# A change to a kernel

A Trainium2 kernel in raw Bass. Each change is traced through the code before it is run; then its result is given, and at the end why.

## The inputs

From the reference program:

~~~python
kernel_name = 'mk_seq_preln_d1_jaxref_r4_43890f'
_drawn_inputs = setup_inputs
def setup_inputs(seed: int=0):
    np.random.seed(seed)
    _w = jnp.asarray
    def _L0_attn_setup():
        import jax, jax.numpy as jnp
        import numpy as np
        HEADS = 32
        key = jax.random.key(seed)
        ks = jax.random.split(key, 5)
        H = 1024
        B, S = (2, 512)
        w_scale = 1.0 / np.sqrt(H)
        return {'x': jax.random.normal(ks[0], (B, S, H), dtype=jnp.float32), 'attn_qkvw': jax.random.normal(ks[1], (H, 3 * H), dtype=jnp.float32) * w_scale, 'attn_qkvb': jax.random.normal(ks[2], (3 * H,), dtype=jnp.float32) * 0.02, 'attn_ow': jax.random.normal(ks[3], (H, H), dtype=jnp.float32) * w_scale, 'attn_ob': jax.random.normal(ks[4], (H,), dtype=jnp.float32) * 0.02}
    _L0_attn_in = _L0_attn_setup()
    def _L0_ffn_setup():
        import jax, jax.numpy as jnp
        import numpy as np
        D = 1024
        F = 2752
        B, S = (4, 512)
        key = jax.random.key(seed)
        k_x, k_g, k_u, k_d = jax.random.split(key, 4)
        scale = 0.02
        return {'x': jax.random.normal(k_x, (B, S, D), dtype=jnp.float32), 'W_gate': jax.random.normal(k_g, (F, D), dtype=jnp.float32) * scale, 'W_up': jax.random.normal(k_u, (F, D), dtype=jnp.float32) * scale, 'W_down': jax.random.normal(k_d, (D, F), dtype=jnp.float32) * scale}
    _L0_ffn_in = _L0_ffn_setup()
    _d = {'L0_attn_x': _L0_attn_in['x'], 'L0_attn_attn_qkvw': _L0_attn_in['attn_qkvw'], 'L0_attn_attn_qkvb': _L0_attn_in['attn_qkvb'], 'L0_attn_attn_ow': _L0_attn_in['attn_ow'], 'L0_attn_attn_ob': _L0_attn_in['attn_ob'], 'L0_ffn_W_gate': _L0_ffn_in['W_gate'], 'L0_ffn_W_up': _L0_ffn_in['W_up'], 'L0_ffn_W_down': _L0_ffn_in['W_down']}
    _x0 = _d['L0_attn_x']
    _d['L0_attn_x'] = jax.random.normal(jax.random.fold_in(jax.random.key(seed), 1), (2, 1024, 1024), dtype=_x0.dtype)
    del _x0
    return _d
def setup_inputs(seed=0):
    import zlib
    import numpy as np
    out = dict(_drawn_inputs(seed))
    spreads = {}
    factors = {'L0_attn_attn_qkvb': 2.756, 'L0_attn_attn_ob': 2.815}
    for name, (base, spread) in spreads.items():
        noise = np.random.default_rng([zlib.crc32(name.encode()), seed]).standard_normal(out[name].shape)
        drawn = base * np.exp(spread * noise) if base else spread * noise
        out[name] = jnp.asarray(drawn.astype(out[name].dtype))
    for name, factor in factors.items():
        out[name] = (out[name] * factor).astype(out[name].dtype)
    return out
~~~

## The kernel

This version passes the check below. Parts that the changes do not touch are left out, as marked.

~~~python
import concourse.bass as bass
from concourse import mybir
from contextlib import ExitStack
B, S, H, HEADS, HD, F = 2, 1024, 1024, 32, 32, 2752
P = 128
KT = H // P
TT = S // P
NF = (F + P - 1) // P
FL = F - (NF - 1) * P
GH = 8
NG = HEADS // GH
ALL = B * HEADS
VW = 66
NPU = 5
LAG = 3
LEAD = 48
PACE = 3
AHEAD = 11
EPS = 1e-5
SCALE = HD ** -0.5
POOL_PL = (1, 4, 7, 10, 13)
NU = NF - 1
CH = NF // 2
DP = TT // 2 * B
AHEAD_G = 5
RING = 7
NW = 3 * NG
FIRST = [(0,), (1,), (2, 3), (4, 5), (6, 7)]
PARTS = [[(0, 0)], [(1, 1), (0, 1), (0, 0)], [(1, 1), (0, 1)], [(0, 1), (0, 0)], [(1, 1), (0, 1), (0, 0), (1, 0)], [(1, 0)], [(1, 1)]]
TAKEN = [0, 2, 4, 6, 8, 9, 10, 11, 11]
PLACE = [(0, 1, 2, 3, 4, 5, 6), (1, 2, 4, 0, 3, 6, 5)]
def schedule():
    steps, made, later, clock = [], {}, [], [0]
    def step(*s):
        steps.append(s)
        made[s] = clock[0]
    def defer(units, *s):
        later.append([units, s])
    follow = {}
    def due():
        clock[0] += 1
        for d in later:
            d[0] -= 1
        for d in [d for d in later if d[0] <= 0]:
            later.remove(d)
            step(*d[1])
            for units, s in follow.get(d[1][0], lambda *a: ())(*d[1][1:]):
                defer(units, *s)
    def until(*s):
        while s not in made:
            due()
# ... lines 52 to 68 left out
    def paired(n, i):
        for m in (2 * i, 2 * i + 1):
            for g in range(2):
                step("tr", n, m, g)
        step("e", n, i)
    def transposed(n, t):
        for g in range(2):
            step("tr", n, t, g)
            step("trh", n, t, g)
            step("trl", n, t, g)
    def norm(i):
        step("norm", i)
        for t in FIRST[i]:
            if t + 4 < TT:
                step("xload", t + 4)
    loads = [0]
    def loaded(i):
        while loads[0] <= min(i, B * NW - 1):
            n = loads[0]
            if n:
                until("wlo", n - 1, 3)
            step("wload", n)
            for q in range(4):
                defer(5 + (4 if n > 2 else 1) * q, "whi", n, q)
            loads[0] += 1
    groups = []
    def bank(rest=1):
        while len(groups) >= 2 and clock[0] < made.get(groups[-2], clock[0]) + rest:
            yield None
    def past(g):
        while g >= 2 and ("ctx", GH * (g - 1) - 1, TT - 1, 1) not in made:
            yield None
    def v_group(g):
        loaded(3 * g + 1)
        until("wlo", 3 * g, 3)
        yield from past(g)
        for t in range(TT):
            yield from v_tile(g, t)
        loaded(3 * g + 2)
    def v_tile(g, t):
        yield from bank()
        for k in range(KT):
            step("v", g, t, k)
            if k == KT - 1:
                groups.append(("vl", g, t))
                defer(2, "vh", g, t)
            yield 1.5
# ... lines 116 to 148 left out
    def turned(t):
        while ("nready", 1, t) not in made:
            yield None
        for g in range(2):
            yield from bank(2)
            step("tr", 1, t, g)
            groups.append(("trl", 1, t, g))
            defer(1, "trh", 1, t, g)
            yield 2
        if t + 5 < TT:
            defer(2, "nload", 1, t + 5)
    def second_batch():
        defer(5, "nload", 1, 4)
        yield from turned(2)
        loaded(NW + 1)
        yield from past(NG)
        for t in range(TT):
            yield from v_tile(NG, t)
            if t + 3 < TT:
                yield from turned(t + 3)
        loaded(NW + 2)
        yield from qk_chunk(KT, 0)
        yield from qk_chunk(KT, 1)
# ... lines 172 to 225 left out
    def background():
        for b in range(B):
            if b:
                yield from second_batch()
            for c in range(1, KT):
                if c % 2 == 0:
                    yield from v_group(NG * b + c // 2)
                yield from qk_chunk(KT * b + c, 0)
                yield from qk_chunk(KT * b + c, 1)
        yield from project(0)
    def run(steps_of):
        for _ in steps_of:
            due()
    def load_stack(j):
        if j < ALL:
            while ("qk", j // 4, 1, 1, KT - 1) not in made:
                more()
            for what in range(2):
                for half in range(2):
                    until("qkst", j // 4, what, half)
            step("stack", j)
    def scores(j, t, half):
        step("a", j, t, half)
        if t == TT - 1 and half == 1:
            step("mm", j)
            defer(2, "mrow", j)
# ... lines 252 to 281 left out
    def target(s):
        for (s0, w0), (s1, w1) in zip(marks, marks[1:]):
            if s <= s1:
                return w0 + (w1 - w0) * (s - s0) / (s1 - s0)
        return 1e9
    bg, spent = background(), 0
    def more():
        nonlocal spent
        w = next(bg)
        if w is None:
            due()
        else:
            spent += w
        return w
    def fill(s):
        nonlocal spent
        most = spent + 6
        while spent < min(target(s) + 4, most):
            w = next(bg, None)
            if w is None:
                break
            spent += w
# ... lines 304 to 314 left out
    def context(j, t, half):
        if t == 0 and half == 0:
            while ("v", j // GH, TT - 1, KT - 1) not in made:
                more()
            until("vl", j // GH, TT - 1)
        step("ctx", j, t, half)
        if t == TT - 1:
            step("u", j, half)
            if half == 1:
                defer(2, "ust", j)
                if j % 4 == 3:
                    sums.append(j // 4)
    def inverse(c):
        until("ust", 4 * c + 3)
        step("zin", c)
        defer(6 if c < B * KT - 1 else 4, "zinv", c)
# ... lines 331 to 378 left out
def products(u):
    return 3 if u % NF == NU else 7
def operands(u):
    return 2 if u % NF == NU else 7
def feed_forward(step):
# ... lines 384 to 386 left out
    follow = {}
    def then(u, q, *steps):
        follow.setdefault((u, q), []).extend(steps)
    for m in range(3, 7):
# ... lines 391 to 395 left out
        if i < 3:
            then(2 + 2 * i, 5, ("nload", 3, 2 * i + 2), ("nload", 3, 2 * i + 3))
    for m, at_, hi, lo in ((0, (NU - 1, 1), (NU - 1, 3), (NU - 1, 4)), (1, (NU - 1, 2), (NU - 1, 4), (NU - 1, 5)),
                           (2, (NU - 1, 4), (NU - 1, 6), (NU, 0)), (3, (NU, 0), (NU, 0), (NU, 0)), (4, (NU, 1), (NF, 0), (NF, 0)),
                           (5, (NU, 1), (NF, 1), (NF, 2)), (6, (NU, 2), (NF, 1), (NF, 1))):
        then(*at_, ("bload", 1, m))
        then(*hi, ("bhi", 1, m))
        then(*lo, ("blo", 1, m))
    late = B * NF
    for v in range(2):
        then(late - 5, 2 * v, ("hin", v))
        then(late - 4, 2 * v, ("hsp", v))
    for f, at_ in enumerate([(late - 2, 1)] * 4 + [(late - 2, 2)] * 4 + [(late - 2, 4)] * 3):
        then(*at_, ("tload", f))
    for f, at_ in enumerate([(late - 2, q) for q in (3, 3, 4, 4, 5, 5, 6, 6)] + [(late - 1, 0), (late - 1, 0), (late - 1, 1)]):
        then(*at_, ("tsp", f))
# ... lines 412 to 448 left out
    down(step)
def down(step):
    visits = 7 * DP
    step("hin", 2)
    for v in range(visits):
        q, j = divmod(v, DP)
        if v + 2 < visits:
            step("hsp", v + 2)
        if q < 6:
            for f in range(TAKEN[j], TAKEN[j + 1]):
                step("tload", CH * (q + 1) + f)
                if len(PARTS[q + 1]) > 1:
                    step("tadd", CH * (q + 1) + f)
            for f in range(TAKEN[j - 1], TAKEN[j]) if j else ():
                step("tsp", CH * (q + 1) + f)
        for block in {2: "x", 4: "zu", 5: "y"}.get(q, ""):
            step("yin", block, j)
            step("yadd", block, j)
        step("y", v)
        if q == 4 and j:
            step("out", "z", j - 1)
        if q == 5:
            step("out", *("yx"[0], j - 1) if j else ("z", DP - 1))
            if j > 1:
                step("out", "x", j - 2)
        if q == 6:
            step("out", *[("x", DP - 2), ("x", DP - 1)][j] if j < 2 else ("u", j - 2))
            if j == 0:
                step("out", "y", DP - 1)
        if v + 3 < visits:
            step("hin", v + 3)
    for j in range(DP - 2, DP):
        step("out", "u", j)
def of_v(g, t):
    return g * TT + t + 1
def of_qk(c, what, half):
    return (c * 2 + what) * 2 + half + 1
def of_tile(j, t, half):
    return (j * TT + t) * 2 + half + 1
def of_split(i):
    return 4 * (i + 1)
def of_part(c, half):
    return 2 * c + half + 1
def of_tr(n, t, g):
    return (n * TT + t) * 2 + g + 1
def of_norm(n, t):
    return n * TT + t + 1
def of_rstd(n, i=0):
    return i + 1 if n == 0 else len(FIRST) + n
def of_o(n, half):
    return 2 * n + half + 1
def of_product(u, q):
    return u // NF * (7 * NU + 3) + u % NF * 7 + q + 1
def of_operand(u, q):
    return u // NF * (7 * NU + 2) + u % NF * 7 + q + 1
def of_sum(u, n):
    return u // NF * (7 * NU + 2) + u % NF * 7 + n + 1
def of_weights(u, n):
    return u // NF * 4 * NU + u % NF * 4 + n + 1
def of_hidden(u, half):
    return 2 * u + (half if u % NF < NU else 1 - half) + 1
def of_block(b, m):
    return 2 * (7 * b + m + 1)
def of_block_of(b, q):
    return of_block(b, PLACE[b].index(q))
def of_down(q, j, n=0):
    return (0, 0, DP, 2 * DP, 4 * DP, 5 * DP, 6 * DP)[q] + (2 * j + n if q == 3 else j) + 1
def of_combined(m):
    q, f = divmod(m, CH)
    return sum(CH * (len(p) - 1) for p in PARTS[:q]) + (f + 1) * (len(PARTS[q]) - 1)
def of_y_part(block, j):
    return {"x": j, "z": DP + 2 * j, "u": DP + 2 * j + 1, "y": 3 * DP + j}[block] + 1
def of_pair(n, i):
    return 4 * (4 * (n - 2) + i + 1)
def on_pool(n):
    return n % 16 in POOL_PL and n // 16 < ALL - 1
def pool_lows(n):
    heads = min(n // 16, ALL - 1)
    return heads * len(POOL_PL) + (sum(m < n % 16 for m in POOL_PL) if heads < ALL - 1 else 0)
class Line:
    def __init__(self, engine, sems):
        self.engine, self.sems, self.passed = engine, sems, {}
    def wait_ge(self, name, n):
        if n > self.passed.get(name, 0):
            self.passed[name] = n
            self.engine.wait_ge(self.sems[name], n)
SEMS = ["d_const", "d_w", "g_wh", "v_wl", "p_tr", "a_xh", "v_xl", "v_st", "v_var", "a_sd", "v_rq", "v_n", "d_s", "v_ss",
# ... lines 536 to 542 left out
def program(nc, x, wqkv, bqkv, wo, bo, wgu, wt, wd, ident, out):
    f32, f32r = mybir.dt.float32, mybir.dt.float32r
    ALU, ACT, AX = mybir.AluOpType, mybir.ActivationFunctionType, mybir.AxisListType
    ctx = ExitStack()
    with ctx:
        s = {name: ctx.enter_context(nc.semaphore(name)) for name in SEMS}
        ps = [ctx.enter_context(nc.psum_tensor(f"ps{i}", [P, 512], f32)) for i in range(8)]
        def sb(name, shape, dt=f32):
            return ctx.enter_context(nc.sbuf_tensor(name, shape, dt))
        base = -(-nc.sbuf_base // 32) * 32
# ... lines 553 to 564 left out
        def at(name, kb, shape, dt=f32, start=None):
            return nc.alloc_sbuf_tensor_at(name, shape, dt, offset=(zone if start is None else start) + int(1024 * kb))
# ... lines 567 to 588 left out
        xr = [at(f"xr{i}", (145, 149, 44)[i], [P, H]) for i in range(3)]
        oraw = [at(f"oraw{i}", (32, 16)[i], [P, KT, 256]) for i in range(2)]
        bo_b = at("bo_b", 141, [P, H])
        eb = at("eb", 48, [P, 7, 4, P])
        bq = [(72, None), (88, None), (104, None)] + [(16 * i, base) for i in range(4)]
        bh = [at(f"bh{q}", kb, [P, 4, 512], f32r, start) for q, (kb, start) in enumerate(bq)]
        bl = [at(f"bl{q}", kb + 8, [P, 4, 512], f32r, start) for q, (kb, start) in enumerate(bq)]
        braw = [at(f"braw{q}", kb + 8, [P, 4, 512], f32, start) for q, (kb, start) in enumerate(bq)]
        whole = [at(f"whole{q}", kb, [P, 4, 512]) for q, kb in enumerate((80, 96, 112, 120, 128, 48, 56))]
# ... lines 598 to 606 left out
        tl = [at(f"tl{i}", kb + 2, [P, 512], f32r, start) for i, (kb, start) in enumerate(tq)]
        traw = [at(f"traw{i}", kb + 2, [P, 512], f32, start) for i, (kb, start) in enumerate(tq)]
        tt = [[at(f"tt{i}_{n}", kb, [P, 512], f32, start) for n, (kb, start) in enumerate(places)]
              for i, places in enumerate([[(56, base), (58, base), (60, base)], [(62, base), (128, None), (130, None)]])]
        sh = [at(f"sh{i}", (48, 59, 136)[i], [P, CH, P], f32r) for i in range(3)]
        sl_ = [at(f"sl{i}", (53.5, 64.5, 141.5)[i], [P, CH, P], f32r) for i in range(3)]
        sraw = [at(f"sraw{i}", (53.5, 64.5, 141.5)[i], [P, CH, P]) for i in range(3)]
        blocks = {n: [at(f"block_{n}{j}", kb + 2 * j, [P, 512]) for j in range(DP)] for n, kb in zip("xuyz", (72, 0, 16, 32))}
        yb = [at(f"yb{i}", (70, 132, 134, 153)[i], [P, 512]) for i in range(4)]
        def internal(name, shape):
            return nc.dram_tensor(name, shape, f32, kind="Internal").ap()
        q_d = internal("q_d", (2, B * H, S))
# ... lines 619 to 621 left out
        r_d = internal("r_d", (ALL, S))
        n_d = internal("n_d", (2, B * H, S))
        y_d = internal("y_d", (B, S, H))
        b_d = internal("b_d", (P, 7, 4, 512))
        a_d = internal("a_d", (B, 7, P, CH, S // 2))
        plan = schedule()
        def halves(half):
            return slice(512 * half, 512 * half + 512)
        def tile_of(t):
            return slice(P * t, P * t + P)
        def tile_at(m):
            return 4 * (m % 2) + m // 2
        def tr_bank(n, t, g):
            return ps[4 * (n - 2) + 2 * (t % 2) + g]
        def last_use(u, q):
            return of_product(u, q if u % NF < NU else q + 1)
        split_order = [(u, q) for u in range(B * NF) for q in range(operands(u))]
        def ring_free(n):
            return last_use(*split_order[n - RING]) if n >= RING else 0
        def bank_read(n):
            b, r = divmod(n, 7 * NU + 3)
            u, q = b * NF + min(r // 7, NU), r - 7 * min(r // 7, NU)
            if q == 0:
                return "a_x", u + 1
            return "v_po", of_sum(u, q - 1 if q < 3 or u % NF == NU else q)
        def gu_operand(u, q):
            raw, (s0, s1) = graw[u % 2], gs[u % 2]
            if u % NF == NU:
                return raw[:, 0, 4 * q:4 * q + 4, :]
            return (raw[:, 0, 0:4, :], s1[:, :, :], raw[:, 1, 0:4, :], s0[:, :, :], raw[:, 1, 4:8, :], raw[:, 0, 4:8, :], s1[:, :, :])[q]
        def block_raw(b, m):
            return (braw if b else whole)[PLACE[b][m]]
        def parts_of(n, i):
            return [eb[:, q, :, :] if n == 3 else whole[q][:, :, tile_of(i)] for q in range(7)]
        def block_free(b, q):
            return of_product(NF * b - 2, q) if q in (1, 2, 4) else of_product(NF * b - 1, {0: 0, 3: 1, 6: 1, 5: 2}[q])
        def slice_free(m):
            u = B * NF - 1
            return of_product(u - 1, (1, 1, 1, 1, 2, 2, 2, 2, 4, 4, 4)[m]) if m < CH else of_product(u, 2)
        def slice_loads(m):
            return sum(len(PARTS[q]) for q in range(m // CH % 2, m // CH + 1, 2))
        def slice_temps(m):
            return tt[(m - CH) % 2]
        def down_read(v):
            q, j = divmod(v, DP)
            return ("v_dp", of_down(q, j, 1)) if q else ("a_dx", j + 1)
        def pe_program(e):
            pe = Line(e, s)
            freed, groups = {}, 0
            a_free, scored = [("v_mx", 0), ("v_mx", 0)], 0
            def product3(dst, ah, al, bh, bl, k, last):
                e.matmul(dst, ah, bh, start=(k == 0), stop=False)
                e.matmul(dst, al, bh, start=False, stop=False)
                return e.matmul(dst, ah, bl, start=False, stop=last)
            for what, *at_ in plan:
                if what == "tr":
# ... lines 678 to 689 left out
                    else:
                        bk, src = tr_bank(n, t, g), turn[n][t]
                        if t >= 2:
                            pe.wait_ge("a_e", of_pair(n, t // 2 - 1))
                            pe.wait_ge("v_e", of_pair(n, t // 2 - 1))
                        elif n == 2:
                            pe.wait_ge("a_ph", of_tile(ALL - 1, TT - 1, 1))
# ... lines 697 to 774 left out
                elif what == "o":
                    n, half, k = at_
                    sl, z = n % 3, halves(half)
                    if k == 0:
                        nb = groups % 2
                        groups += 1
                        pe.wait_ge(f"d_ct{sl}", 32 * (n // 3 + 1))
                        pe.wait_ge("v_ol", 8 * (half + 1))
                        pe.wait_ge(*freed[nb])
# ... lines 784 to 787 left out
                elif what == "g":
# ... lines 789 to 791 left out
                    if n >= 4:
                        pe.wait_ge(*bank_read(n - 4))
                    else:
                        pe.wait_ge("a_e", of_pair(2, 3))
                        pe.wait_ge("v_e", of_pair(2, 3))
                    if u % NF < NU:
                        terms = [(q, q)]
                    else:
                        terms = [[(0, 0)], [(0, 3), (1, 6)], [(1, 5)]][q]
                    for i, (w, x_) in enumerate(terms):
                        r = of_operand(u, w)
                        pe.wait_ge("v_gl", r)
                        pe.wait_ge("v_bl", of_block_of(b, x_))
                        sl = (r - 1) % RING
                        for k in range(4):
                            m = product3(bk[:, :], gh[sl][:, k, :], gl[sl][:, k, :], bh[x_][:, k, :], bl[x_][:, k, :], 4 * i + k,
                                         4 * i + k == 4 * len(terms) - 1)
                    m.then_inc(s["p_g"], 1)
                elif what == "y":
                    v, = at_
                    q, j = divmod(v, DP)
                    bk = ps[v % 8]
                    if v >= 8:
                        pe.wait_ge(*down_read(v - 8))
                    elif v < 4:
                        for n in range(1, 5):
                            pe.wait_ge(*bank_read(of_product(B * NF - 1, 2) - n))
                    else:
                        pe.wait_ge("a_e", of_pair(3, 3))
                        pe.wait_ge("v_e", of_pair(3, 3))
                    pe.wait_ge("v_sl", v + 1)
                    for f in range(CH):
# ... lines 824 to 828 left out
        def act_program(e):
            act = Line(e, s)
            for what, *at_ in plan:
# ... lines 832 to 891 left out
                elif what == "ohi":
# ... lines 893 to 896 left out
                    act.wait_ge("p_v", of_v(B * NG - 1, TT - 1))
                    e.activation(xh[:, k, z], oraw[i % 2][:, k, :], ACT.Copy).then_inc(s["a_oh"], 1)
                elif what == "e":
                    n, i = at_
                    part = parts_of(n, i)
                    if n == 3:
                        act.wait_ge("v_bl", of_block(0, 6))
                        act.wait_ge("d_bs", 16 * i)
                    for q, m, g in ((0, 0, 0), (5, 0, 1), (2, 1, 0), (6, 1, 1)):
                        act.wait_ge("p_tr", of_tr(n, 2 * i + m, g))
                        src = tr_bank(n, m, g)[:, :].rearrange("p (k c) -> p k c", k=4)
                        e.activation(part[q], src, ACT.Copy).then_inc(s["a_e"], 1)
                elif what == "bhi":
                    b, m = at_
                    q = PLACE[b][m]
                    if b:
                        act.wait_ge(f"d_b{q}", 16)
                        act.wait_ge("p_g", block_free(b, q))
                    else:
                        act.wait_ge("v_e", of_pair(2, 3))
                        act.wait_ge("p_o", of_o(B * TT - 1, 1) if q >= 3 else 0)
                    for i in range(2):
                        z = slice(2 * i, 2 * i + 2)
                        e.activation(bh[q][:, z, :], block_raw(b, m)[:, z, :], ACT.Copy).then_inc(s["a_bh"], 1)
                elif what == "gsp":
                    u, q = at_
# ... lines 923 to 949 left out
                elif what == "hsp":
                    v, = at_
                    act.wait_ge(f"d_h{v % 3}", 16 * (v // 3 + 1))
                    e.activation(sh[v % 3][:, :, :], sraw[v % 3][:, :, :], ACT.Copy).then_inc(s["a_sh"], 1)
                elif what == "tsp":
                    m, = at_
                    a = m % (2 * CH)
                    act.wait_ge(f"d_t{a}", 16 * slice_loads(m))
                    if len(PARTS[m // CH]) > 1:
                        act.wait_ge("g_t", of_combined(m))
                    e.activation(th[a][:, :], traw[a][:, :], ACT.Copy).then_inc(s["a_th"], 1)
                elif what == "y":
                    v, = at_
                    if v < DP:
                        act.wait_ge("p_y", v + 1)
                        act.wait_ge("v_bl", of_block(1, 6))
                        e.activation(blocks["x"][v][:, :], ps[v % 8][:, :], ACT.Copy).then_inc(s["a_dx"], 1)
        def dve_program(e):
            dve = Line(e, s)
            stat = 0
            def reciprocal_root(n, z, i=0):
                nonlocal stat
                v, sd, r, u, q = *(rs[:, i, z] for i in range(4)), rq[:, n, z]
                e.tensor_scalar(v, mv[:, n, z, 1], EPS, None, ALU.add).then_inc(s["v_var"], 1)
                dve.wait_ge("a_sd", of_rstd(n, i))
                e.reciprocal(r, sd).then_inc(s["v_st"], 1)
# ... lines 976 to 984 left out
            for what, *at_ in plan:
# ... lines 986 to 1090 left out
                elif what == "cl":
# ... lines 1092 to 1095 left out
                    bias = bqkv_c[:, 2 * KT + c % KT:2 * KT + c % KT + 1]
                    e.scalar_tensor_tensor(cl[i][:, :], ca[i][:, :], bias, ch[i][:, :], ALU.add, ALU.subtract).then_inc(s["v_cl"], 1)
                elif what == "olo":
                    i, n = at_
                    k, z = slice(2 * n, 2 * n + 2), slice(256 * i, 256 * i + 256)
                    dve.wait_ge("a_oh", i * 4 + n + 1)
                    e.tensor_tensor(xl[:, k, z], oraw[i % 2][:, k, :], xh[:, k, z], ALU.subtract).then_inc(s["v_ol"], 1)
                elif what == "osum":
                    n, half = at_
                    z = halves(half)
                    dve.wait_ge("p_o", of_o(n, half))
                    dve.wait_ge("g_xr", n + 1)
                    e.tensor_tensor(xr[n % 3][:, z], ps[6 + bank_of["o", n, half]][:, :], xr[n % 3][:, z], ALU.add).then_inc(s["v_o"], 1)
                elif what == "e":
                    n, i = at_
                    first = of_pair(n, i) - 4
                    b12, b21, b22 = (tr_bank(n, m, g)[:, :].rearrange("p (k c) -> p k c", k=4) for m, g in ((1, 0), (0, 1), (1, 1)))
                    part = parts_of(n, i)
                    dve.wait_ge("d_bs", 16 * i if n == 3 else 0)
                    dve.wait_ge("p_tr", of_tr(n, 2 * i + 1, 1))
                    dve.wait_ge("a_e", first + 3)
                    e.tensor_tensor(part[3], b12, part[0], ALU.subtract).then_inc(s["v_e"], 1)
                    dve.wait_ge("a_e", first + 4)
                    e.tensor_tensor(part[2], b22, part[2], ALU.subtract).then_inc(s["v_e"], 1)
                    dve.wait_ge("v_e", first + 1)
                    e.tensor_tensor(part[1], b22, part[3], ALU.subtract).then_inc(s["v_e"], 1)
                    dve.wait_ge("v_e", first + 3)
                    e.scalar_tensor_tensor(part[4], b21, -1.0, part[1], ALU.mult, ALU.add).then_inc(s["v_e"], 1)
                elif what == "blo":
                    b, m = at_
                    q = PLACE[b][m]
                    for i in range(2):
                        z = slice(2 * i, 2 * i + 2)
                        dve.wait_ge("a_bh", of_block(b, m) - 1 + i)
                        e.tensor_tensor(bl[q][:, z, :], block_raw(b, m)[:, z, :], bh[q][:, z, :], ALU.subtract).then_inc(s["v_bl"], 1)
                elif what == "gsp":
                    u, q = at_
                    n = of_operand(u, q) - 1
                    dve.wait_ge("a_gh", n + 1)
                    e.tensor_tensor(gl[n % RING][:, :, :], gu_operand(u, q), gh[n % RING][:, :, :], ALU.subtract).then_inc(s["v_gl"], 1)
                elif what == "g":
                    u, q = at_
# ... lines 1138 to 1140 left out
                    bk = ps[(n - 1) % 4]
                    dve.wait_ge("p_g", n)
                    if u % NF == NU:
                        dve.wait_ge("a_x", u + 1)
# ... lines 1145 to 1185 left out
                elif what == "hsp":
                    v, = at_
                    dve.wait_ge("a_sh", v + 1)
                    e.tensor_tensor(sl_[v % 3][:, :, :], sraw[v % 3][:, :, :], sh[v % 3][:, :, :], ALU.subtract).then_inc(s["v_sl"], 1)
                elif what == "tsp":
                    m, = at_
                    a = m % (2 * CH)
                    dve.wait_ge("a_th", m + 1)
                    e.tensor_tensor(tl[a][:, :], traw[a][:, :], th[a][:, :], ALU.subtract).then_inc(s["v_tl"], 1)
                elif what == "y":
                    v, = at_
                    q, j = divmod(v, DP)
                    if q == 0:
                        continue
                    bk = ps[v % 8]
                    x_, u_, y_, z_ = (blocks[n][j] for n in "xuyz")
                    dve.wait_ge("p_y", v + 1)
                    if q == 1:
                        dve.wait_ge("a_dx", j + 1)
                        e.tensor_tensor(u_[:, :], bk[:, :], x_[:, :], ALU.add).then_inc(s["v_dp"], 1)
                    elif q == 2:
                        dve.wait_ge("v_dp", of_down(1, j))
# ... lines 1208 to 1214 left out
                    elif q == 5:
                        dve.wait_ge("g_y", of_y_part("x", j))
                        e.tensor_tensor(x_[:, :], bk[:, :], x_[:, :], ALU.add).then_inc(s["v_dp"], 1)
                    else:
                        dve.wait_ge("g_y", of_y_part("u", j))
# ... lines 1220 to 1299 left out
                        e.tensor_tensor(traw[a][:, :], traw[a][:, :], slice_temps(m)[n - 1][:, :], op).then_inc(s["g_t"], 1)
# ... lines 1301 to 1307 left out
        def sp_program(e):
            sp = Line(e, s)
            def copy(dst, src, name):
                dst, src = (a.bitcast(f32) if a.dtype == f32r else a for a in (dst, src))
                e.dma_start(dst, src).then_inc(s[name], 16)
            for what, *at_ in plan:
# ... lines 1314 to 1457 left out
                    copy(y_d[b, tile_of(t), :], xr[n % 3][:, :], f"d_ys{n % 3}")
                elif what == "bst":
                    n, i = at_
                    sp.wait_ge("a_e", of_pair(n, i))
                    sp.wait_ge("v_e", of_pair(n, i))
                    copy(b_d[:, :, :, tile_of(i)], eb[:, :, :, :], "d_bs")
                elif what == "bload":
                    b, m = at_
                    sp.wait_ge("d_bs", 16 * 4)
                    q = PLACE[b][m]
                    sp.wait_ge("p_g", block_free(b, q))
                    copy(braw[q][:, :, :], b_d[:, q, :, :], f"d_b{q}")
                elif what == "gin":
                    u, = at_
                    if u >= 2:
                        sp.wait_ge("v_gl", of_operand(u - 2, operands(u - 2) - 1))
# ... lines 1474 to 1492 left out
                elif what == "hin":
                    v, = at_
                    q, j = divmod(v, DP)
                    b, i = divmod(j, TT // 2)
                    sp.wait_ge(f"d_a{q}", 16 * CH * (b + 1))
                    if v >= 3:
                        sp.wait_ge("p_y", v - 2)
                    elif v == 2:
                        for a in range(7):
                            sp.wait_ge(f"d_a{a}", 16 * CH * B)
                        sp.wait_ge("p_g", of_product(B * NF - 1, 2))
                    copy(sraw[v % 3][:, :, :], a_d[b, q, :, :, tile_of(i)], f"d_h{v % 3}")
                elif what == "tload":
                    m, = at_
                    q, f = divmod(m, CH)
                    a = m % (2 * CH)
                    if q >= 2:
                        sp.wait_ge("p_y", DP * (q - 1))
                    else:
                        sp.wait_ge("p_g", slice_free(m))
                    if len(PARTS[q]) > 1 and m >= CH + 2:
                        sp.wait_ge("g_t", of_combined(m - 2))
                    for n, (fh, nh) in enumerate(PARTS[q]):
                        to = slice_temps(m)[n - 1] if n else traw[a]
                        copy(to[:, :], wd[tile_of(f + CH * fh), halves(nh)], f"d_t{a}")
# ... lines 1518 to 1523 left out
                elif what == "out":
# ... lines 1525 to 1530 left out
                    copy(out[b, tile_of(i + t), halves(nh)], blocks[block][j][:, :], "d_out")
            sp.wait_ge("d_out", 16 * 4 * DP)
        bank_of = {}
        taken = {"bg": 0, "a": 0}
        for step in plan:
# ... lines 1536 to 1551 left out
def kernel(L0_attn_x, L0_attn_attn_qkvw, L0_attn_attn_qkvb, L0_attn_attn_ow, L0_attn_attn_ob,
# ... lines 1553 to 1559 left out
    def rows_first(w):
        return c(w.reshape(-1, P, KT, P).transpose(0, 3, 2, 1))
# ... lines 1562 to 1573 left out
    args = [nc.dram_tensor(f"in_{n}", a.shape, mybir.dt.from_np(a.dtype), kind="ExternalInput").ap() for n, a in arrays.items()]
    args.append(nc.dram_tensor("out_0", (B, S, H), mybir.dt.float32, kind="ExternalOutput").ap())
# ... lines 1576 to 1579 left out
~~~

## The check

Each version is built for the chip and then run in the instruction-level simulator with its race detector on. The run must end, and the outputs must be finite and agree with the reference within bounds. A version can fail by a data race, a semaphore race, a deadlock, NaN or inf, wrong values, a read of memory that it has not written, or a refusal by the build. The simulator fills memory that was never written with NaN and refuses most reads of bytes that still belong to an earlier tile.

## Change 1, to the kernel above

~~~diff
--- before.py
+++ after.py
@@ -27,8 +27,9 @@
 NW = 3 * NG
 FIRST = [(0,), (1,), (2, 3), (4, 5), (6, 7)]
 PARTS = [[(0, 0)], [(1, 1), (0, 1), (0, 0)], [(1, 1), (0, 1)], [(0, 1), (0, 0)], [(1, 1), (0, 1), (0, 0), (1, 0)], [(1, 0)], [(1, 1)]]
-TAKEN = [0, 2, 4, 6, 8, 9, 10, 11, 11]
-PLACE = [(0, 1, 2, 3, 4, 5, 6), (1, 2, 4, 0, 3, 6, 5)]
+TAKEN = [0, 2, 4, 6, 8, 10, 11, 11, 11]
+PLACE = [(0, 1, 2, 3, 4, 5, 6), (1, 2, 4)]
+WHOLE = (0, 3, 5, 6)
 def schedule():
     steps, made, later, clock = [], {}, [], [0]
     def step(*s):
@@ -396,15 +397,18 @@
         if i < 3:
             then(2 + 2 * i, 5, ("nload", 3, 2 * i + 2), ("nload", 3, 2 * i + 3))
     for m, at_, hi, lo in ((0, (NU - 1, 1), (NU - 1, 3), (NU - 1, 4)), (1, (NU - 1, 2), (NU - 1, 4), (NU - 1, 5)),
-                           (2, (NU - 1, 4), (NU - 1, 6), (NU, 0)), (3, (NU, 0), (NU, 0), (NU, 0)), (4, (NU, 1), (NF, 0), (NF, 0)),
-                           (5, (NU, 1), (NF, 1), (NF, 2)), (6, (NU, 2), (NF, 1), (NF, 1))):
-        then(*at_, ("bload", 1, m))
+                           (2, (NU - 1, 4), (NU - 1, 6), (NU, 0))):
+        then(*at_, ("bload", PLACE[1][m]))
         then(*hi, ("bhi", 1, m))
         then(*lo, ("blo", 1, m))
+    for q, at_ in ((0, (NU, 0)), (3, (NU, 1)), (5, (NU, 2)), (6, (NU, 2))):
+        then(*at_, ("bload", q))
     late = B * NF
     for v in range(2):
         then(late - 5, 2 * v, ("hin", v))
         then(late - 4, 2 * v, ("hsp", v))
+    then(late - 1, 0, ("hin", 2))
+    then(late - 1, 2, ("hsp", 2))
     for f, at_ in enumerate([(late - 2, 1)] * 4 + [(late - 2, 2)] * 4 + [(late - 2, 4)] * 3):
         then(*at_, ("tload", f))
     for f, at_ in enumerate([(late - 2, q) for q in (3, 3, 4, 4, 5, 5, 6, 6)] + [(late - 1, 0), (late - 1, 0), (late - 1, 1)]):
@@ -449,17 +453,16 @@
     down(step)
 def down(step):
     visits = 7 * DP
-    step("hin", 2)
     for v in range(visits):
         q, j = divmod(v, DP)
-        if v + 2 < visits:
+        if 2 < v + 2 < visits:
             step("hsp", v + 2)
         if q < 6:
             for f in range(TAKEN[j], TAKEN[j + 1]):
                 step("tload", CH * (q + 1) + f)
                 if len(PARTS[q + 1]) > 1:
                     step("tadd", CH * (q + 1) + f)
-            for f in range(TAKEN[j - 1], TAKEN[j]) if j else ():
+            for f in range(TAKEN[j - 2], TAKEN[j - 1]) if j > 1 else ():
                 step("tsp", CH * (q + 1) + f)
         for block in {2: "x", 4: "zu", 5: "y"}.get(q, ""):
             step("yin", block, j)
@@ -518,8 +521,10 @@
     return sum(CH * (len(p) - 1) for p in PARTS[:q]) + (f + 1) * (len(PARTS[q]) - 1)
 def of_y_part(block, j):
     return {"x": j, "z": DP + 2 * j, "u": DP + 2 * j + 1, "y": 3 * DP + j}[block] + 1
+def of_pair_hi(n, i):
+    return 4 * (i + 1) if n == 2 else 16 + 6 * (i + 1)
 def of_pair(n, i):
-    return 4 * (4 * (n - 2) + i + 1)
+    return 4 * (i + 1) if n == 2 else 16 + 8 * (i + 1)
 def on_pool(n):
     return n % 16 in POOL_PL and n // 16 < ALL - 1
 def pool_lows(n):
@@ -590,6 +595,8 @@
         oraw = [at(f"oraw{i}", (32, 16)[i], [P, KT, 256]) for i in range(2)]
         bo_b = at("bo_b", 141, [P, H])
         eb = at("eb", 48, [P, 7, 4, P])
+        eh = [at(f"eh{i}", kb, [P, 4, P], f32r) for i, kb in enumerate((62, 128, 130, 132))]
+        el = [at(f"el{i}", 48 + 2 * q, [P, 4, P], f32r) for i, q in enumerate(WHOLE)]
         bq = [(72, None), (88, None), (104, None)] + [(16 * i, base) for i in range(4)]
         bh = [at(f"bh{q}", kb, [P, 4, 512], f32r, start) for q, (kb, start) in enumerate(bq)]
         bl = [at(f"bl{q}", kb + 8, [P, 4, 512], f32r, start) for q, (kb, start) in enumerate(bq)]
@@ -607,12 +614,13 @@
         tl = [at(f"tl{i}", kb + 2, [P, 512], f32r, start) for i, (kb, start) in enumerate(tq)]
         traw = [at(f"traw{i}", kb + 2, [P, 512], f32, start) for i, (kb, start) in enumerate(tq)]
         tt = [[at(f"tt{i}_{n}", kb, [P, 512], f32, start) for n, (kb, start) in enumerate(places)]
-              for i, places in enumerate([[(56, base), (58, base), (60, base)], [(62, base), (128, None), (130, None)]])]
-        sh = [at(f"sh{i}", (48, 59, 136)[i], [P, CH, P], f32r) for i in range(3)]
-        sl_ = [at(f"sl{i}", (53.5, 64.5, 141.5)[i], [P, CH, P], f32r) for i in range(3)]
-        sraw = [at(f"sraw{i}", (53.5, 64.5, 141.5)[i], [P, CH, P]) for i in range(3)]
-        blocks = {n: [at(f"block_{n}{j}", kb + 2 * j, [P, 512]) for j in range(DP)] for n, kb in zip("xuyz", (72, 0, 16, 32))}
-        yb = [at(f"yb{i}", (70, 132, 134, 153)[i], [P, 512]) for i in range(4)]
+              for i, places in enumerate([[(56, base), (58, base), (60, base)], [(62, base), (142, None), (144, None)],
+                                                                                                [(120, None), (122, None), (124, None)]])]
+        sh = [at(f"sh{i}", (48, 59, 128)[i], [P, CH, P], f32r) for i in range(3)]
+        sl_ = [at(f"sl{i}", (53.5, 64.5, 82.5)[i], [P, CH, P], f32r) for i in range(3)]
+        sraw = [at(f"sraw{i}", (53.5, 64.5, 82.5)[i], [P, CH, P]) for i in range(3)]
+        blocks = {n: [at(f"block_{n}{j}", kb + 2 * j + (54 if n == "x" and j > 4 else 0), [P, 512]) for j in range(DP)] for n, kb in zip("xuyz", (72, 0, 16, 32))}
+        yb = [at(f"yb{i}", (70, 146, 148, 153)[i], [P, 512]) for i in range(4)]
         def internal(name, shape):
             return nc.dram_tensor(name, shape, f32, kind="Internal").ap()
         q_d = internal("q_d", (2, B * H, S))
@@ -622,7 +630,7 @@
         r_d = internal("r_d", (ALL, S))
         n_d = internal("n_d", (2, B * H, S))
         y_d = internal("y_d", (B, S, H))
-        b_d = internal("b_d", (P, 7, 4, 512))
+        b_d = internal("b_d", (P, 11, 4, 512))
         a_d = internal("a_d", (B, 7, P, CH, S // 2))
         plan = schedule()
         def halves(half):
@@ -661,7 +669,7 @@
         def slice_loads(m):
             return sum(len(PARTS[q]) for q in range(m // CH % 2, m // CH + 1, 2))
         def slice_temps(m):
-            return tt[(m - CH) % 2]
+            return tt[(m - CH) % 3]
         def down_read(v):
             q, j = divmod(v, DP)
             return ("v_dp", of_down(q, j, 1)) if q else ("a_dx", j + 1)
@@ -690,7 +698,7 @@
                     else:
                         bk, src = tr_bank(n, t, g), turn[n][t]
                         if t >= 2:
-                            pe.wait_ge("a_e", of_pair(n, t // 2 - 1))
+                            pe.wait_ge("a_e", of_pair_hi(n, t // 2 - 1))
                             pe.wait_ge("v_e", of_pair(n, t // 2 - 1))
                         elif n == 2:
                             pe.wait_ge("a_ph", of_tile(ALL - 1, TT - 1, 1))
@@ -792,7 +800,7 @@
                     if n >= 4:
                         pe.wait_ge(*bank_read(n - 4))
                     else:
-                        pe.wait_ge("a_e", of_pair(2, 3))
+                        pe.wait_ge("a_e", of_pair_hi(2, 3))
                         pe.wait_ge("v_e", of_pair(2, 3))
                     if u % NF < NU:
                         terms = [(q, q)]
@@ -801,7 +809,10 @@
                     for i, (w, x_) in enumerate(terms):
                         r = of_operand(u, w)
                         pe.wait_ge("v_gl", r)
-                        pe.wait_ge("v_bl", of_block_of(b, x_))
+                        if b and x_ in WHOLE:
+                            pe.wait_ge(f"d_b{x_}", 32)
+                        else:
+                            pe.wait_ge("v_bl", of_block_of(b, x_))
                         sl = (r - 1) % RING
                         for k in range(4):
                             m = product3(bk[:, :], gh[sl][:, k, :], gl[sl][:, k, :], bh[x_][:, k, :], bl[x_][:, k, :], 4 * i + k,
@@ -810,14 +821,14 @@
                 elif what == "y":
                     v, = at_
                     q, j = divmod(v, DP)
-                    bk = ps[v % 8]
+                    bk = ps[(v + 4) % 8]
                     if v >= 8:
                         pe.wait_ge(*down_read(v - 8))
-                    elif v < 4:
+                    elif v >= 4:
                         for n in range(1, 5):
                             pe.wait_ge(*bank_read(of_product(B * NF - 1, 2) - n))
                     else:
-                        pe.wait_ge("a_e", of_pair(3, 3))
+                        pe.wait_ge("a_e", of_pair_hi(3, 3))
                         pe.wait_ge("v_e", of_pair(3, 3))
                     pe.wait_ge("v_sl", v + 1)
                     for f in range(CH):
@@ -901,11 +912,17 @@
                     part = parts_of(n, i)
                     if n == 3:
                         act.wait_ge("v_bl", of_block(0, 6))
-                        act.wait_ge("d_bs", 16 * i)
-                    for q, m, g in ((0, 0, 0), (5, 0, 1), (2, 1, 0), (6, 1, 1)):
+                        act.wait_ge("d_bs", 80 * i)
+                    moves = ((0, 0, 0), (5, 0, 1), (2, 1, 0), (6, 1, 1))
+                    for q, m, g in moves:
                         act.wait_ge("p_tr", of_tr(n, 2 * i + m, g))
                         src = tr_bank(n, m, g)[:, :].rearrange("p (k c) -> p k c", k=4)
-                        e.activation(part[q], src, ACT.Copy).then_inc(s["a_e"], 1)
+                        to = eh[WHOLE.index(q)][:, :, :] if n == 3 and q in (5, 6) else part[q]
+                        e.activation(to, src, ACT.Copy).then_inc(s["a_e"], 1)
+                    if n == 3:
+                        for k, q in enumerate((0, 3)):
+                            act.wait_ge("v_e", of_pair(n, i) - 7)
+                            e.activation(eh[k][:, :, :], part[q], ACT.Copy).then_inc(s["a_e"], 1)
                 elif what == "bhi":
                     b, m = at_
                     q = PLACE[b][m]
@@ -962,8 +979,8 @@
                     v, = at_
                     if v < DP:
                         act.wait_ge("p_y", v + 1)
-                        act.wait_ge("v_bl", of_block(1, 6))
-                        e.activation(blocks["x"][v][:, :], ps[v % 8][:, :], ACT.Copy).then_inc(s["a_dx"], 1)
+                        act.wait_ge("v_bl", of_block(1, 2))
+                        e.activation(blocks["x"][v][:, :], ps[(v + 4) % 8][:, :], ACT.Copy).then_inc(s["a_dx"], 1)
         def dve_program(e):
             dve = Line(e, s)
             stat = 0
@@ -1108,19 +1125,25 @@
                     e.tensor_tensor(xr[n % 3][:, z], ps[6 + bank_of["o", n, half]][:, :], xr[n % 3][:, z], ALU.add).then_inc(s["v_o"], 1)
                 elif what == "e":
                     n, i = at_
-                    first = of_pair(n, i) - 4
+                    first, copied = of_pair(n, i - 1) if i else 16 * (n - 2), of_pair_hi(n, i - 1) if i else 16 * (n - 2)
+                    part = parts_of(n, i)
                     b12, b21, b22 = (tr_bank(n, m, g)[:, :].rearrange("p (k c) -> p k c", k=4) for m, g in ((1, 0), (0, 1), (1, 1)))
-                    part = parts_of(n, i)
-                    dve.wait_ge("d_bs", 16 * i if n == 3 else 0)
+                    dve.wait_ge("d_bs", 80 * i if n == 3 else 0)
                     dve.wait_ge("p_tr", of_tr(n, 2 * i + 1, 1))
-                    dve.wait_ge("a_e", first + 3)
+                    dve.wait_ge("a_e", copied + 3)
                     e.tensor_tensor(part[3], b12, part[0], ALU.subtract).then_inc(s["v_e"], 1)
-                    dve.wait_ge("a_e", first + 4)
+                    dve.wait_ge("a_e", copied + 4)
                     e.tensor_tensor(part[2], b22, part[2], ALU.subtract).then_inc(s["v_e"], 1)
                     dve.wait_ge("v_e", first + 1)
                     e.tensor_tensor(part[1], b22, part[3], ALU.subtract).then_inc(s["v_e"], 1)
                     dve.wait_ge("v_e", first + 3)
                     e.scalar_tensor_tensor(part[4], b21, -1.0, part[1], ALU.mult, ALU.add).then_inc(s["v_e"], 1)
+                    if n == 3:
+                        e.tensor_tensor(el[2][:, :, :], b21, eh[2][:, :, :], ALU.subtract).then_inc(s["v_e"], 1)
+                        e.tensor_tensor(el[3][:, :, :], b22, eh[3][:, :, :], ALU.subtract).then_inc(s["v_e"], 1)
+                        for k, q in enumerate((0, 3)):
+                            dve.wait_ge("a_e", copied + 5 + k)
+                            e.tensor_tensor(el[k][:, :, :], part[q], eh[k][:, :, :], ALU.subtract).then_inc(s["v_e"], 1)
                 elif what == "blo":
                     b, m = at_
                     q = PLACE[b][m]
@@ -1197,7 +1220,7 @@
                     q, j = divmod(v, DP)
                     if q == 0:
                         continue
-                    bk = ps[v % 8]
+                    bk = ps[(v + 4) % 8]
                     x_, u_, y_, z_ = (blocks[n][j] for n in "xuyz")
                     dve.wait_ge("p_y", v + 1)
                     if q == 1:
@@ -1458,15 +1481,18 @@
                     copy(y_d[b, tile_of(t), :], xr[n % 3][:, :], f"d_ys{n % 3}")
                 elif what == "bst":
                     n, i = at_
-                    sp.wait_ge("a_e", of_pair(n, i))
+                    sp.wait_ge("a_e", of_pair_hi(n, i))
                     sp.wait_ge("v_e", of_pair(n, i))
-                    copy(b_d[:, :, :, tile_of(i)], eb[:, :, :, :], "d_bs")
+                    copy(b_d[:, 0:7, :, tile_of(i)], eb[:, :, :, :], "d_bs")
+                    for k in range(4):
+                        copy(b_d[:, 7 + k, :, tile_of(i)], eh[k][:, :, :], "d_bs")
                 elif what == "bload":
-                    b, m = at_
-                    sp.wait_ge("d_bs", 16 * 4)
-                    q = PLACE[b][m]
-                    sp.wait_ge("p_g", block_free(b, q))
+                    q, = at_
+                    sp.wait_ge("d_bs", 80 * 4)
+                    sp.wait_ge("p_g", block_free(1, q))
                     copy(braw[q][:, :, :], b_d[:, q, :, :], f"d_b{q}")
+                    if q in WHOLE:
+                        copy(bh[q][:, :, :], b_d[:, 7 + WHOLE.index(q), :, :], f"d_b{q}")
                 elif what == "gin":
                     u, = at_
                     if u >= 2:
@@ -1498,9 +1524,9 @@
                     if v >= 3:
                         sp.wait_ge("p_y", v - 2)
                     elif v == 2:
-                        for a in range(7):
-                            sp.wait_ge(f"d_a{a}", 16 * CH * B)
-                        sp.wait_ge("p_g", of_product(B * NF - 1, 2))
+                        sp.wait_ge("p_g", of_product(B * NF - 1, 0))
+                    else:
+                        sp.wait_ge("d_bs", 80 * 4)
                     copy(sraw[v % 3][:, :, :], a_d[b, q, :, :, tile_of(i)], f"d_h{v % 3}")
                 elif what == "tload":
                     m, = at_
@@ -1510,8 +1536,10 @@
                         sp.wait_ge("p_y", DP * (q - 1))
                     else:
                         sp.wait_ge("p_g", slice_free(m))
-                    if len(PARTS[q]) > 1 and m >= CH + 2:
-                        sp.wait_ge("g_t", of_combined(m - 2))
+                    if len(PARTS[q]) > 1:
+                        sp.wait_ge("g_t", of_combined(m - 3))
+                        for i in (3, 2, 1, 6, 4, 5, 0):
+                            sp.wait_ge(f"d_a{i}", 16 * CH * B)
                     for n, (fh, nh) in enumerate(PARTS[q]):
                         to = slice_temps(m)[n - 1] if n else traw[a]
                         copy(to[:, :], wd[tile_of(f + CH * fh), halves(nh)], f"d_t{a}")
~~~

### Trace

1. Hunks in order.
- `TAKEN`, `PLACE`, `WHOLE`: weight-slice pacing changes; batch 1 splits only blocks 1, 2, 4.
- `feed_forward`: `bload` carries q; `hin 2` and `hsp 2` move to (late-1, 0) and (late-1, 2).
- `down`: no `hin 2`, no `hsp` at v=0, `tsp` one visit later.
- `of_pair_hi`/`of_pair`: for n=3, 6 `a_e` and 8 `v_e` per pair.
- Buffers: `eh` at 62, 128, 130, 132; `el` on `eb` slots 0, 3, 5, 6; a third `tt` set at 120-126; `tt[1]` gets 142, 144; `sh2` 128; `sl2`/`sraw2` 82.5; `x` blocks 5-7 at 136-142; `yb` 146, 148. `b_d` grows to 11 parts.
- PE: waits renamed; `d_b` 32 for WHOLE; `y` uses `ps[(v + 4) % 8]`.
- ACT/DVE `e`: high and low halves formed on chip for n=3.
- SP: five DMAs per `bst`, two per WHOLE `bload`, changed `hin` and `tload` waits.

2. Counts of `e`. For n=2, ACT and DVE each give 4 per pair, 16 in all. For n=3, ACT gives 4+2=6 and DVE 4+2+2=8. At i=0, `first`=16 and `copied`=16; at i=1 they are 24 and 22; at i=3, 40 and 34. The finals are of_pair_hi(3,3)=40 and of_pair(3,3)=48, matching 16+24 and 16+32. `of_pair(n, i) - 7` is 17 at i=0, which is first+1, the `part[3]` increment.

3. Can ACT read `part[0]` or `part[3]` early, or DVE overwrite them early? The ACT copies wait v_e first+1. The DVE `part[3]` op behind that waited a_e copied+3, so `part[0]` (copied+1) has landed as well. `el[0]` waits copied+5 and `el[1]` copied+6, after ACT's reads. `part[1]`, which reads `part[3]`, is complete by the wait first+3 before `part[4]`. `el[2]` and `el[3]` read `eh[2]`, `eh[3]`, written at copied+2 and copied+4; DVE has waited copied+4. The PSUM operands are `b21` for q=5, (0,1), and `b22` for q=6, (1,1), the banks ACT copied. One PSUM input each, SBUF output: legal.

4. Do ACT and DVE hold each other? ACT's four copies need PE, `d_bs` and the earlier `v_bl` of_block(0, 6); DVE `part[3]` needs three of them; ACT's fifth needs `part[3]`; DVE's `el[0]` needs the fifth. The chain has no cycle. New ACT work touches no PSUM, so it adds no bank conflict.

5. Reuse of `eb` and `eh`. `bst` waits both counts, then issues 1+4 DMAs, 80 on `d_bs`. The next pair's ACT and DVE wait 80*i; `bst` i+1 cannot issue before that, so increments do not mix across pairs. The Trainium skill's DMA page says only the full increment means the data landed; 80 is the full sum. The i=0 writes to 62-64 and 128-134 follow `v_bl` of_block(0,6), the last read of `whole` 4 and 6. The allocations at lines 598-606 are left out, so another tenant there cannot be excluded or shown.

6. `bload`. It waits `d_bs` 320, then `block_free(1,q)`: products (21,0), (21,1), (21,2), (21,1) for q=0, 3, 5, 6. Their steps follow (NU,0), (NU,1), (NU,2), (NU,2). For u=21 the terms are block 0, then 3 and 6, then 5, so each wait follows the last reader. `braw[q]` has the bytes of `bl[q]` and receives `eb` slot q, which now holds `el`; `bh[q]` receives parts 7+k, `eh`. PE waits 32, both DMAs. Copies are bitcast to f32, so dtypes agree.

7. Blocks 1, 2, 4 of batch 1: `of_block(1,m)` runs 16, 18, 20, three splits of two after 14. `of_block_of` looks up only these three in the shortened tuple, since WHOLE takes the other branch. `of_block(1, 2)`=20 is reachable.

8. `hin 2` writes 82.5-88, inside `bl0` (80-88). It waits of_product(43,0); at u=43 product 0 alone uses block 0. `sh2` at 128-133.5 overlays `eh` 1-3: SP saw `d_bs` 320 before issuing, and `hsp` waits that DMA's `d_h2`, so the stores have finished. `hin` 0 and 1 now wait 320 too, covering 48-64. Order of `hsp` stays 0, 1, 2 then 3 at v=1, so v_sl counts hold.

9. Banks of `y`. v=0..3 use 4-7, last held by transposes of n=3, freed by 40 and 48. v=4..7 use 0-3 and wait the last four `bank_read`s. At v=8 bank 4 waits `down_read(0)`. ACT and DVE use the same (v+4) formula.

10. `x` blocks. j=0..4 occupy 72-82, old `bh0` and part of `bl0`; `p_y` v+1 follows all `g` matmuls, and those start and complete in program order by the Trainium skill's TensorE page. j=5..7 occupy 136-142. Could hidden-activation stores still read there, now that `hin 2` lost the `d_a` waits? `tload` m=11 at v=0 waits all seven `d_a` on SP, and `hin 3` comes after it; y 5 needs `hin 5`, later again. The removed waits are thus regained before j=5.

11. `tt` rotation. m=11 uses set 0, 12 set 1, 13 set 2, 14 set 0 again. The wait at m=14 is of_combined(11)=2, both adds of slice 11. At m=22 it is of_combined(19)=18; at m=54, of_combined(51) covers the slice using the same set. m=11 gives of_combined(8)=0, harmless. Sets at 120-126 and 142-146 are first written after the `d_a` waits, and base 56-64 after of_product(43,2).

12. `TAKEN` pacing: loads 2,2,2,2,2,1 at j=0..5; splits at j=2..7 take 0-2 up to 10-11, all 11 before the next pass. `tload` waits `p_y` 8(q-1), which only earlier visits feed, so SP does not wait on work behind it. `yb` at 146-150 clears 142-146 and is first filled at q=2.

13. Weighing. No printed line shows a fault; counts, aliases and slot turns all close. The riskiest new access is `sraw2` over `bl0`, closed by `sp.wait_ge("p_g", of_product(B * NF - 1, 0))`. What stays open is the left-out placement of the feed-forward buffers near 120-150. The forecast is a pass.

Verdict before the run: it passes the check (chance of passing: 80 in 100).

### Result

The version read memory that it had not written, or went out of bounds.

~~~text
RuntimeError: Attempt to read data for sbuf tensor eb_133 (id: 102) accessed memory that's potentially conflicting with
  - el0_138 (line 571, 
~~~

## Trying a fix

The message, cut after `line 571,`, names a read through `eb` and the conflicting tensor `el0`. `el[0]` is a separate allocation at 48, which is `eb` slot 0. DVE writes the low half through `el[0]`; then `bst` reads all seven slots through `eb[:, :, :, :]`, so those bytes belong to another tensor. Slots 3, 5 and 6 repeat this with `el[1]` to `el[3]`. The separate `el` tensors set it off; waits cannot cure it. A repair can write the slots as part of `eb`, keeping the f32r output. Views of `eb` do that and leave the 80 of `d_bs` unchanged, where separate stores would alter the counts. The same slip stands in `bload`: it fills `braw[q]` for q in `WHOLE`, while PE reads the low half through `bl[q]`, so that copy must target `bl[q]`.

~~~diff
--- before.py
+++ after.py
@@ -597,5 +597,5 @@
         eb = at("eb", 48, [P, 7, 4, P])
         eh = [at(f"eh{i}", kb, [P, 4, P], f32r) for i, kb in enumerate((62, 128, 130, 132))]
-        el = [at(f"el{i}", 48 + 2 * q, [P, 4, P], f32r) for i, q in enumerate(WHOLE)]
+        el = [eb[:, q, :, :].bitcast(f32r) for q in WHOLE]
         bq = [(72, None), (88, None), (104, None)] + [(16 * i, base) for i in range(4)]
         bh = [at(f"bh{q}", kb, [P, 4, 512], f32r, start) for q, (kb, start) in enumerate(bq)]
@@ -1140,9 +1140,9 @@
                     e.scalar_tensor_tensor(part[4], b21, -1.0, part[1], ALU.mult, ALU.add).then_inc(s["v_e"], 1)
                     if n == 3:
-                        e.tensor_tensor(el[2][:, :, :], b21, eh[2][:, :, :], ALU.subtract).then_inc(s["v_e"], 1)
-                        e.tensor_tensor(el[3][:, :, :], b22, eh[3][:, :, :], ALU.subtract).then_inc(s["v_e"], 1)
+                        e.tensor_tensor(el[2], b21, eh[2][:, :, :], ALU.subtract).then_inc(s["v_e"], 1)
+                        e.tensor_tensor(el[3], b22, eh[3][:, :, :], ALU.subtract).then_inc(s["v_e"], 1)
                         for k, q in enumerate((0, 3)):
                             dve.wait_ge("a_e", copied + 5 + k)
-                            e.tensor_tensor(el[k][:, :, :], part[q], eh[k][:, :, :], ALU.subtract).then_inc(s["v_e"], 1)
+                            e.tensor_tensor(el[k], part[q], eh[k][:, :, :], ALU.subtract).then_inc(s["v_e"], 1)
                 elif what == "blo":
                     b, m = at_
@@ -1491,5 +1491,5 @@
                     sp.wait_ge("d_bs", 80 * 4)
                     sp.wait_ge("p_g", block_free(1, q))
-                    copy(braw[q][:, :, :], b_d[:, q, :, :], f"d_b{q}")
+                    copy((bl if q in WHOLE else braw)[q][:, :, :], b_d[:, q, :, :], f"d_b{q}")
                     if q in WHOLE:
                         copy(bh[q][:, :, :], b_d[:, 7 + WHOLE.index(q), :, :], f"d_b{q}")
~~~

Each slot of `eb` is now written and stored through the same tensor, and PE reads the `bl[q]` that the DMA filled. Addresses, sizes, DMA counts and semaphore counts stay the same. The new risk is small: a slice of `eb` must accept `bitcast`, as the slices in `copy` do. The larger risk is a second fault hidden until now, likely in the left-out placements near 120 to 150 or in the new slice turns. A pass is more likely than not. Chance of passing: 77 in 100.

The patched version passed the check.

The run confirms that writing the low parts through views of `eb`, and loading `WHOLE` lows through `bl[q]`, passes the check; the patched version was not run on a chip. It only quiets the check: the same bytes move in the same order, with the same waits and counts. It gives up nothing of the change. The `bload` hunk was not tested alone, so its need rests on the code. No other place to mend shows.

## Why change 1 failed

The deciding rule is the check's: most reads are refused where their bytes still belong to another tensor, whatever the addresses and waits say. Before the change, ACT and DVE wrote `eb` through `eb` itself, and `bst` read it so. Every batch 1 block was read through `braw` after its load and then written through `bl` by DVE before PE read it.

A chip would not be harmed by this read: SBUF is addressed by bytes, both names cover the same float-sized words, and `bst` waits on `a_e` and `v_e` first. The repair satisfies the ownership check and the bytes moved stay the same. No chip run is shown.

The trace in hindsight. Step 5 fell short at "`bst` waits both counts, then issues 1+4 DMAs". That is true, but it checked order and counts, not under which name the store reads. Step 1 had noted "`el` on `eb` slots 0, 3, 5, 6", which with the store of `eb[:, :, :, :]` was enough to find the fault before any run.

Step 6 made the same slip: "`braw[q]` has the bytes of `bl[q]` and receives `eb` slot q, which now holds `el`" accepted an alias as a write, though PE reads `bl[x_][:, k, :]`. Step 13 then said "No printed line shows a fault" and that the aliases close, which is false for both reads.

The counts of steps 2 and 5 hold, and the patched version keeps them: 40 and 48 in the end, 80 per pair on `d_bs`. Step 11's "of_combined(19)=18" recounts right: 11 to 19 is nine slices of two adds. Its m=54 example holds too: there q=4, three adds each, with slice 51 in the same set.

To carry over. When a change lays a new tensor over part of an existing one, check each later read, a DMA's read of its source included, against the tensor through which those bytes were last written; equal addresses and correct waits do not satisfy a simulator that tracks ownership by tensor.
